# A change to a kernel

A Trainium2 kernel in raw Bass. Each change is traced through the code before it is run; then its result is given, and at the end why.

## The inputs

The reference program's inputs, by name, type and shape:

~~~text
L0_attn_x: float32 [8, 1024, 512]
L0_attn_Wq: float32 [512, 512]
L0_attn_bq: float32 [512]
L0_attn_Wk: float32 [512, 512]
L0_attn_bk: float32 [512]
L0_attn_Wv: float32 [512, 512]
L0_attn_bv: float32 [512]
L0_attn_q_conv: float32 [512, 4]
L0_attn_k_conv: float32 [512, 4]
L0_attn_v_conv: float32 [512, 4]
L0_attn_Wa: float32 [512, 16]
L0_attn_ba: float32 [16]
L0_attn_Wb: float32 [512, 16]
L0_attn_bb: float32 [16]
L0_attn_Wg: float32 [512, 512]
L0_attn_bg: float32 [512]
L0_attn_gn_scale: float32 [512]
L0_attn_gn_bias: float32 [512]
L0_attn_Wo: float32 [512, 512]
L0_attn_bo: float32 [512]
L0_ffn_W_r: float32 [512, 512]
L0_ffn_W_k: float32 [512, 512]
L0_ffn_W_v: float32 [512, 512]
L0_ffn_mu_r: float32 [512]
L0_ffn_mu_k: float32 [512]
~~~

## The kernel

This version passes the check below. Parts that the changes do not touch are left out, as marked.

~~~python
from contextlib import ExitStack
import concourse.bass as bass
from concourse import mybir
F32 = mybir.dt.float32
F32R = mybir.dt.float32r
ALU = mybir.AluOpType
ACT = mybir.ActivationFunctionType
P = 128
C = 512
KT = C // P
B, S = 8, 1024
TOK = 512
# ... lines 13 to 42 left out
def ffn_phase(nc, tag, src, dst, w_dram, mu_dram):
    with ExitStack() as ctx:
# ... lines 45 to 95 left out
        def _(sp):
# ... lines 97 to 105 left out
            def slot(t, ahead, last=False):
                sp.wait_ge(out_ready, t)
                sp.dma_start(xres[:], src[t, :, :, :]).then_inc(xres_loaded, 16)
                if ahead:
                    load_x(t + 2)
                if last:
                    for m in range(KT):
                        if m < KT - 1:
                            sp.wait_ge(out_piece, m + 1)
                        else:
                            sp.wait_ge(out_ready, t + 1)
                        sp.dma_start(dst[t, :, m, :], out[:, m, :]).then_inc(stored, 16)
                else:
                    sp.wait_ge(out_ready, t + 1)
                    sp.dma_start(dst[t, :, :, :], out[:]).then_inc(stored, 16)
            load_x(1)
            with sp.Fori(0, NT - 2) as t:
# ... lines 123 to 127 left out
        def _(dve):
# ... lines 129 to 185 left out
            def slot(t, ahead, first=False):
                if ahead:
                    centre(t + 1)
                mix_rest(t, "k", 1)
                if first:
                    weight_low("v", 0)
                    weight_low("v", 1)
                if ahead:
                    deviations(t + 1)
                    normalise(t + 1)
                act_rest(t, 0)
                if ahead:
                    differ(t + 1)
                act_rest(t, 1)
                if ahead:
                    mixes(t + 1, "r", 0)
                act_rest(t, 2)
                act_rest(t, 3)
                if ahead:
                    mix_rest(t + 1, "r", 0)
                if ahead == 2:
                    sums(t + 2)
                if ahead:
                    mixes(t + 1, "k", 1)
                for m in range(KT):
                    dve.wait_ge(v_done, KT * t + m + 1)
                    dve.wait_ge(gated, KT * t + m + 1)
                    nc.vector.scalar_tensor_tensor(out=gate[:, m, :], in0=ring[(8 + m) % 6][:], scalar=0.5,
                                                   in1=gate[:, m, :], op0=ALU.mult, op1=ALU.mult).then_inc(v_used, 1)
# ... lines 215 to 281 left out
            with dve.Fori(1, NT - 2) as t:
# ... lines 283 to 286 left out
        def _(pool):
# ... lines 288 to 292 left out
            def slot(t, more):
                if more:
                    squares(t + 1)
                pool.wait_ge(xres_loaded, 16 * t + 16)
                pool.wait_ge(stored, 16 * t)
                for m in range(KT):
                    pool.wait_ge(v_used, KT * t + m + 1)
                    added = nc.gpsimd.tensor_tensor(out[:, m, :], gate[:, m, :], xres[:, m, :], ALU.add)
                    if m == KT - 1:
                        added.then_inc(out_ready, 1)
                    elif not more:
                        added.then_inc(out_piece, 1)
            build_identity(nc, pool, ident[:], ident_step)
            with pool.Fori(0, NT - 1) as t:
# ... lines 307 to 309 left out
        def _(act):
# ... lines 311 to 336 left out
            def slot(t, more):
                if more:
                    square(t + 1)
                for m in range(3):
                    gates(t, m)
                gates(t, 3)
                if more:
                    deviation(t + 1)
                activated(t, 0)
                activated(t, 1)
                activated(t, 2)
                activated(t, 3)
                if more:
                    high(t + 1, "r", 0)
                if more:
                    high(t + 1, "k", 1)
# ... lines 353 to 377 left out
            with act.Fori(0, NT - 1) as t:
# ... lines 379 to 381 left out
        def _(pe):
# ... lines 383 to 431 left out
            def slot(t, more, first=False):
                if first:
                    first_r()
                else:
                    if more:
                        mean(t + 1)
                    for m in range(KT):
                        project(t, "r", 0, m, r_done)
                project(t, "k", 1, 0, k_done)
                if more:
                    var(t + 1)
                project(t, "k", 1, 1, k_done)
                if more:
                    spread_rstd(t + 1)
                for m in range(2, KT):
                    project(t, "k", 1, m, k_done)
                pe.wait_ge(w_split["v"], 2)
                pe.wait_ge(gated, KT * t + KT)
                pe.wait_ge(relued, KT * t + 2)
                for k in range(2):
                    pe.wait_ge(act_low, KT * t + k + 1)
                    for m in range(KT):
                        product(nc, ring[(8 + m) % 6][:], *W["v"], m, act_h, act_l, tiles=(k,))
                pe.wait_ge(act_low, KT * t + KT)
                for m in range(KT):
                    product(nc, ring[(8 + m) % 6][:], *W["v"], m, act_h, act_l, tiles=(2, 3)).then_inc(v_done, 1)
# ... lines 458 to 462 left out
            with pe.Fori(1, NT - 1) as t:
                slot(t, True)
            slot(NT - 1, False)
def attn_in_phase(nc, tag, src, streams, coeffs, last_decay, gate_dram, w_dram, wab_dram, bias_dram, ab_bias_dram, conv_dram):
    with ExitStack() as ctx:
# ... lines 468 to 541 left out
        def _(sp):
# ... lines 543 to 564 left out
            def slot(pair, s, ahead):
                t = pair * 4 + s
                if ahead:
                    load_x(t + 2)
                for j in range(3):
                    sp.wait_ge(silued, 12 * t + 4 * j + 4)
                    store_stream(t, j)
                    if j == 1:
                        sp.wait_ge(ends_ready, t + 1)
                        store_rows(pair, s, K_DECAY, decay, 2 * H)
                        sp.dma_start(last_decay.rearrange("h g n -> (h g) n")[:, bass.ds(t * CPT, CPT)],
                                     gamma_end[2 * H:3 * H, :]).then_inc(coeff_stored, 16)
                sp.wait_ge(gate_ready, KT * t + 2 * KT)
                sp.dma_start(gate_dram[bass.ds(t, 1), :, :, :].rearrange("a p k n -> (a p) k n"), gate[:]).then_inc(gate_stored, 16)
                sp.wait_ge(norm_ready, t + 1)
                store_rows(pair, s, K_QNORM, inv_norm, 2 * H)
                store_rows(pair, s, K_KNORM, inv_norm, 3 * H)
                sp.wait_ge(beta_scaled, t + 1)
                store_rows(pair, s, K_BETA, beta, 3 * H)
                sp.wait_ge(gamma_scaled, t + 1)
                store_rows(pair, s, K_QDECAY, gamma_norm, 2 * H)
                store_rows(pair, s, K_KDECAY, gamma_norm, 3 * H)
            load_x(1)
            with sp.Fori(0, PAIRS - 1) as pair:
                for s in range(4):
                    slot(pair, s, True)
            for s in range(4):
                slot(PAIRS - 1, s, s < 2)
# ... lines 593 to 597 left out
        def _(dve):
# ... lines 599 to 699 left out
            def slot(t, s, ahead):
                mask_tails(t)
                if ahead:
                    centre(t + 1)
                for u in (0, 1, 3, 4):
                    convolve(t, u)
                decays(t)
                if ahead == 2:
                    sums(t + 2)
                convolve(t, 6)
                if ahead:
                    deviations(t + 1)
                convolve(t, 7)
                if ahead:
                    normalise(t + 1)
                convolve(t, 9)
                if ahead:
                    low(t + 1, 1 - s)
                convolve(t, 10)
                norms(t)
# ... lines 720 to 733 left out
            with dve.Fori(0, NT // 2 - 1) as r:
# ... lines 735 to 739 left out
        def _(pool):
# ... lines 741 to 749 left out
            def convolve(t, u):
                at = P_STEPS * (P_UNITS * t + u // 3)
                pad, out = padded[2], conv[2]
                def turn():
                    pool.sem_inc(pool_turns, 1)
# ... lines 755 to 767 left out
            def slot(t, more):
                pool.wait_ge(tails_masked, t + 1)
                if more:
                    squares(t + 1)
                for u in (2, 5, 8, 11):
                    convolve(t, u)
# ... lines 774 to 776 left out
            with pool.Fori(0, NT - 1) as t:
# ... lines 778 to 780 left out
        def _(act):
# ... lines 782 to 787 left out
            def high(t, s):
                act.wait_ge(norm_step, t + 1)
                if not isinstance(t, int) or t > 1:
# ... lines 791 to 823 left out
            def slot(t, s, more):
                if more:
                    act.wait_ge(heads_summed, 8 * t)
                    square(t + 1)
                for u in range(12):
                    shift(t, u)
                    if u > 1:
                        silu(t, u - 2, more)
                    if u == 4:
                        act.wait_ge(ab_done, t + 1)
                        act.wait_ge(coeff_stored, COEFF_DMAS * t)
                        nc.scalar.activation(alpha[HROWS, :], ps_ab[HROWS, :], ACT.Sigmoid,
                                             bias=ab_bias[HROWS, :]).then_inc(alpha_ready, 1)
                        nc.scalar.activation(beta[HROWS, :], ps_ab[BROWS, :], ACT.Sigmoid,
                                             bias=ab_bias[BROWS, :]).then_inc(beta_ready, 1)
                    if more and u == 7:
                        deviation(t + 1)
                    if more and u == 10:
                        high(t + 1, 1 - s)
                act.wait_ge(heads_summed, 8 * t + 8)
                nc.scalar.activation(inv_norm[HROWS, :], ps_rows[HROWS, :], ACT.Sqrt).then_inc(rooted, 1)
                silu(t, 10, more)
                act.wait_ge(gate_stored, 16 * t)
                act.wait_ge(w_split["g"], 1)
                for m in range(KT):
                    if m == 2:
                        silu(t, 11, more)
                    act.wait_ge(group_done, 16 * t + 12 + m + 1)
                    nc.scalar.activation(gate[:, m, :], ring[m][:], ACT.Silu, bias=bias[:, 3, m:m + 1]).then_inc(gate_ready, 1)
# ... lines 853 to 856 left out
            act.sem_inc(gate_ready, KT)
# ... lines 858 to 863 left out
            with act.Fori(0, NT // 2 - 1) as r:
# ... lines 865 to 869 left out
        def _(pe):
# ... lines 871 to 889 left out
            def slot(t, s, more):
                pe.wait_ge(x_low, t + 1)
                pe.wait_ge(beta_ready, t)
                pe.wait_ge(ab_split, 1)
                product(nc, ps_ab[:], wab_h, wab_l, 0, xh[s], xl[s]).then_inc(ab_done, 1)
                for u in range(16):
                    j, m = divmod(u, KT)
                    if m == 0:
                        pe.wait_ge(w_split["qkvg"[j]], 1)
                    if more and u == 1:
                        mean(t + 1)
                    if u < 4:
                        pe.wait_ge(gate_ready, KT * t + u + 1)
                    else:
                        pe.wait_ge(biased, 12 * t + u - 3)
                    product(nc, ring[u % 4][:], *W["qkvg"[j]], m, xh[s], xl[s]).then_inc(group_done, 1)
                    if u == 5:
                        pe.wait_ge(heads_selected, 1)
                    if 5 <= u < 13:
                        head_sums(t, u - 5)
                    if more and u == 7:
                        var(t + 1)
                    if more and u == 11:
                        spread_rstd(t + 1)
# ... lines 914 to 917 left out
            with pe.Fori(0, NT // 2 - 1) as r:
# ... lines 919 to 924 left out
PAIRS = B // 2
# ... lines 926 to 930 left out
    return np.stack([np.tile(k, (1, G)) for k in kinds], axis=1).astype(np.float32)
def recurrence_phase(nc, tag, streams, coeffs, last_decay, masks_dram, o_all, parts):
    with ExitStack() as ctx:
        def sb(name, shape, dt=F32):
            return ctx.enter_context(nc.sbuf_tensor(f"{tag}_{name}", shape, dt))
        def pb(name, width):
            t = ctx.enter_context(nc.psum_tensor(f"{tag}_ps_{name}", [P, G * width * CH], F32))
            return t[:].rearrange("p (g w i) -> p g w i", g=G, i=CH)
        def sem(name):
            return nc.alloc_semaphore(f"{tag}_{name}")
        tile = [P, G, CH]
        pair = [P, 2, G, CH]
        flat = "p g i -> p (g i)"
        masks = sb("masks", [P, 3, G * CH])
        early = [sb(f"early{s}", [P, 4, 2, KT, CH]) for s in range(2)]
        k_in = [sb(f"k_in{s}", [P, 2, KT, CH]) for s in range(2)]
        qkv = [sb(f"qkv{s}", [P, 2, 3, KT, CH]) for s in range(2)]
        late = [sb(f"late{s}", [P, 2, 2, KT, CH]) for s in range(2)]
        end_decay = sb("end_decay", [P, KT, B, NCH])
        qk_pe = sb("qk_pe", [P, 2, 2, KT, CH])
        kb = sb("kb", tile)
        dmat, d_norm, kb_t = sb("dmat", tile), sb("d_norm", pair), sb("kb_t", tile)
        d_pair, gqk = sb("d_pair", pair), sb("gqk", pair)
        kwp_next = [sb(f"kwp_next{s}", pair) for s in range(PAIRS)]
        kwp = sb("kwp", pair)
        a_pair, a_in_t, a2_t = sb("a_pair", pair), sb("a_in_t", tile), sb("a2_t", tile)
        tg = sb("tg", pair)
        tf, f_t = sb("tf", pair), sb("f_t", tile)
        yf, f2_t = sb("yf", pair), sb("f2_t", tile)
        f4_t, y2, inv_t = sb("f4_t", tile), sb("y2", tile), sb("inv_t", tile)
        state = sb("state", [P, B, KT, CH])
        state_t, s_decayed = sb("state_t", tile), sb("s_decayed", tile)
        z_t, z, u = sb("z_t", tile), sb("z", tile), sb("u", tile)
        ps_scores, ps_a, ps_tg, ps_f, ps_f2 = pb("scores", 2), pb("a", 2), pb("tg", 2), pb("f", 2), pb("f2", 2)
        ps_end = pb("end", 2)
        ps_chain = pb("chain", 4)
        stat_done = sem("stat_done")
        masks_loaded, state_zero, pe_turns, sp_turns = sem("masks_loaded"), sem("state_zero"), sem("pe_turns"), sem("sp_turns")
        early_loaded, late_loaded = [sem("early0"), sem("early1")], [sem("late0"), sem("late1")]
        qk_loaded, end_loaded = sem("qk"), sem("end_loaded")
        kb_ready, dmat_ready, dnorm_ready = sem("kb"), sem("dmat"), sem("dnorm")
        dpair_ready, kbt_ready, gqk_ready, kw_ready = sem("dpair"), sem("kbt"), sem("gqk"), sem("kw")
        scores_done, apair_ready, aint_ready, pt_ready, t2_ready = (
            sem("scores_done"), sem("apair"), sem("aint"), sem("pt"), sem("t2"))
        a_squared, a2t_ready, g_ready = sem("a_squared"), sem("a2t"), sem("g")
        tg_done, tf_ready, ft_ready = sem("tg_done"), sem("tf"), sem("ft")
        f_squared, y1_ready, f2t_ready, f2_ready = sem("f_squared"), sem("y1"), sem("f2t"), sem("f2")
        f2_squared, f4t_ready, y2_ready = sem("f2_squared"), sem("f4t"), sem("y2r")
        f4_done, inv_ready = sem("f4_done"), sem("inv")
        state_t_ready, sdec_ready, kwp_ready = sem("state_t"), sem("sdec"), sem("kwp")
# ... lines 981 to 986 stand in the diff
        def sequences(t):
            return t.rearrange("p (b g) i -> p b (g i)", b=2)
        def state_of(p):
            return state[:, 2 * p:2 * p + 2].rearrange("p b g i -> p (b g) i")
        def chunk_rows(p, c):
            return streams.rearrange("(b c) p f -> b c p f", c=NCH)[2 * p:2 * p + 2, bass.ds(c, 1), :, :].rearrange("b c p f -> p (b c) f")
        def coeff_rows(h, p, c, first, n):
            rows = coeffs[p, bass.ds(c, 1), first:first + n, :, h * KT:(h + 1) * KT, :]
            return rows.rearrange("a k b g i -> (a k b) (g i)").unsqueeze(0).to_broadcast([HD, 2 * n, KT * CH])
        def load_late(eng, p, c, s):
            for h in range(HG):
                eng.dma_start(late[s][h * HD:(h + 1) * HD].rearrange("p k b g i -> p (k b) (g i)"),
                              coeff_rows(h, p, c, K_QDECAY, 2)).then_inc(late_loaded[s], 16)
            eng.dma_start(qkv[s][:].rearrange("p b s g i -> p b (s g i)"), chunk_rows(p, c)).then_inc(late_loaded[s], 16)
        def load_qk(eng, p, c):
            eng.dma_start(qk_pe[:].rearrange("p b s g i -> p b (s g i)"),
                          chunk_rows(p, c)[:, :, 0:2 * KT * CH]).then_inc(qk_loaded, 16)
        block = ctx.enter_context(nc.Block())
        @block.sync
        def _(sp):
            def load_early(p, c, s):
                for h in range(HG):
                    sp.dma_start(early[s][h * HD:(h + 1) * HD].rearrange("p k b g i -> p (k b) (g i)"),
                                 coeff_rows(h, p, c, K_DECAY, 4)).then_inc(early_loaded[s], 16)
                sp.dma_start(k_in[s][:].rearrange("p b g i -> p b (g i)"),
                             chunk_rows(p, c)[:, :, NK_ * KT * CH:(NK_ + 1) * KT * CH]).then_inc(early_loaded[s], 16)
            load_early(0, 0, 0)
            load_early(1, 0, 1)
            for m in (2, 3, 4):
                if m < 4:
                    sp.wait_ge(scores_done, m - 1)
                    load_qk(sp, m - 1, 0)
                sp.wait_ge(dnorm_ready, m - 1)
                load_early(m % PAIRS, m // PAIRS, m % 2)
            def slot(p, c):
                n = c * PAIRS + p
                more = (lambda ahead: not isinstance(n, int) or n + ahead < STEPS)
                if more(3):
                    sp.wait_ge(scores_done, n + 3)
                    sp.sem_inc(sp_turns, 1)
                    load_qk(sp, (p + 3) % PAIRS, c + (p + 3) // PAIRS)
                elif n + 3 == STEPS:
                    sp.wait_ge(qk_loaded, 16 * STEPS)
                    sp.sem_inc(qk_loaded, 16)
                if more(2):
                    sp.wait_ge(zt_ready, n + 1)
                    sp.sem_inc(sp_turns, 1)
                    load_late(sp, (p + 2) % PAIRS, c + (p + 2) // PAIRS, p % 2)
                if more(5):
                    sp.wait_ge(dnorm_ready, n + 4)
                    sp.sem_inc(sp_turns, 1)
                    load_early((p + 5) % PAIRS, c + (p + 5) // PAIRS, (p + 1) % 2)
            with sp.Fori(0, NCH - 2) as c:
                for p in range(PAIRS):
                    slot(p, c)
            for c in (NCH - 2, NCH - 1):
                for p in range(PAIRS):
                    slot(p, c)
        @block.gpsimd
        def _(pool):
            mul = ALU.mult
            def scale(m, s, loads):
                pool.wait_ge(early_loaded[s], EARLY_LOADS * loads)
                if not isinstance(m, int) or m > 0:
                    pool.wait_ge(scores_done, m)
                    pool.wait_ge(kbt_ready, m)
                nc.gpsimd.tensor_tensor(kb[:], k_in[s][:].rearrange("p b g i -> p (b g) i"),
                                        early[s][:, K_BETA].rearrange("p b g i -> p (b g) i"), mul).then_inc(kb_ready, 1)
            def scale_more(m, s, s4):
                pool.wait_ge(dmat_ready, m + 1)
                if not isinstance(m, int) or m > 0:
                    pool.wait_ge(pt_ready, m)
                nc.gpsimd.tensor_tensor(d_norm[:], dmat[:].unsqueeze(1).to_broadcast(pair),
                                        early[s][:, K_QNORM:K_KNORM + 1].rearrange("p k b g i -> p k (b g) i"),
                                        mul).then_inc(dnorm_ready, 1)
                pool.wait_ge(dnorm_ready, m + 1)
                if not isinstance(m, int) or m > 0:
                    pool.wait_ge(apair_ready, m)
                nc.gpsimd.tensor_tensor(d_pair[:], d_norm[:, 1].unsqueeze(1).to_broadcast(pair),
                                        masks[:, IN_BLOCK:OFF_BLOCK + 1, :].rearrange("p w (g i) -> p w g i", i=CH),
                                        mul).then_inc(dpair_ready, 1)
                pool.wait_ge(kbt_ready, m + 1)
                if not isinstance(m, int) or m > 3:
                    pool.wait_ge(kwp_ready, m - 3)
                nc.gpsimd.tensor_tensor(kwp_next[s4][:, 0], kb_t[:], dmat[:, :, CH - 1:CH].to_broadcast(tile), mul).then_inc(kw_ready, 1)
            def first_inverse(m):
                pool.wait_ge(apair_ready, m + 1)
                if not isinstance(m, int) or m > 0:
                    pool.wait_ge(tf_ready, m)
# ... lines 1076 to 1082 stand in the diff
            def decay_qk(m, s, loads):
                pool.wait_ge(late_loaded[s], LATE_LOADS * loads)
                if not isinstance(m, int) or m > 0:
                    pool.wait_ge(read_done, m)
                nc.gpsimd.tensor_tensor(gqk[:].rearrange("p w (b g) i -> p w b (g i)", b=2),
# ... lines 1088 to 1093 stand in the diff
            scale(1, 1, 1)
            first_inverse(0)
            scale_more(1, 1, 1)
            decay_qk(0, 0, 1)
            first_inverse(1)
            scale(2, 0, 2)
            scale_more(2, 0, 2)
            pool.wait_ge(state_zero, 1)
            pool.wait_ge(end_loaded, 16 * HG)
            def slot(p, c):
                n = c * PAIRS + p
                more = (lambda ahead: not isinstance(n, int) or n + ahead < STEPS)
                if more(3):
                    scale(n + 3, (p + 1) % 2, c * 2 + (p + 3) // 2 + 1)
                elif n + 3 == STEPS:
                    pool.sem_inc(kb_ready, 1)
                if more(2):
                    first_inverse(n + 2)
                decay_state(n, p, c)
                if more(1):
                    decay_qk(n + 1, (p + 1) % 2, c * 2 + (p + 1) // 2 + 1)
                if more(3):
                    scale_more(n + 3, (p + 1) % 2, (p + 3) % PAIRS)
            with pool.Fori(0, NCH - 1) as c:
                for p in range(PAIRS):
                    slot(p, c)
            for p in range(PAIRS):
                slot(p, NCH - 1)
        @block.vector
        def _(dve):
            tr = nc.vector.transpose
            def scans(m, s, loads):
                dve.wait_ge(early_loaded[s], EARLY_LOADS * loads)
                if not isinstance(m, int) or m > 0:
                    dve.wait_ge(kw_ready, m)
                    dve.wait_ge(dnorm_ready, m)
                nc.vector.tensor_tensor_scan(dmat[:].rearrange(flat), early[s][:, K_DECAY].rearrange("p b g i -> p (b g i)"),
                                             masks[:, DELTA, :], 0.0, ALU.mult, ALU.add).then_inc(dmat_ready, 1)
                dve.wait_ge(kb_ready, m + 1)
                tr(kb_t[:], kb[:]).then_inc(kbt_ready, 1)
            def triangles(m, s):
                dve.wait_ge(scores_done, m + 1)
                dve.wait_ge(dpair_ready, m + 1)
                if not isinstance(m, int) or m > 0:
                    dve.wait_ge(a_squared, m)
                    dve.wait_ge(g_ready, m)
                    dve.wait_ge(t2_ready, m)
                nc.vector.tensor_tensor(a_pair[:], ps_scores[:, :, 1, :].unsqueeze(1).to_broadcast(pair), d_pair[:],
                                        ALU.mult).then_inc(apair_ready, 1)
                dve.wait_ge(apair_ready, m + 1)
                tr(a_in_t[:], a_pair[:, 0]).then_inc(aint_ready, 1)
                dve.wait_ge(kw_ready, m + 1)
# ... lines 1146 to 1158 stand in the diff
                dve.wait_ge(zt_ready, n + 1)
                dve.wait_ge(solved, n)
                tr(z[:], z_t[:]).then_inc(z_ready, 1)
            def after_a(m):
                dve.wait_ge(a_squared, m + 1)
                if not isinstance(m, int) or m > 0:
                    dve.wait_ge(tg_done, m)
                    dve.wait_ge(tf_ready, m)
                tr(a2_t[:], ps_a[:, :, 0, :]).then_inc(a2t_ready, 1)
                nc.vector.tensor_tensor(tg[:, 1], a_pair[:, 1], ps_a[:, :, 1, :], ALU.subtract).then_inc(g_ready, 1)
            def after_f(m):
# ... lines 1170 to 1176 stand in the diff
                dve.wait_ge(tg_done, m + 1)
                dve.wait_ge(t2_ready, m + 1)
                dve.wait_ge(g_ready, m + 1)
                if not isinstance(m, int) or m > 0:
                    dve.wait_ge(f_squared, m)
                    dve.wait_ge(y1_ready, m)
                nc.vector.tensor_tensor(tf[:], tg[:], both(ps_tg), ALU.add).then_inc(tf_ready, 1)
                dve.wait_ge(tf_ready, m + 1)
                tr(f_t[:], tf[:, 1]).then_inc(ft_ready, 1)
            def after_f2(m):
                dve.wait_ge(f2_squared, m + 1)
                if not isinstance(m, int) or m > 0:
                    dve.wait_ge(f4_done, m)
                tr(f4_t[:], ps_f2[:, :, 1, :]).then_inc(f4t_ready, 1)
                dve.wait_ge(y1_ready, m + 1)
                if not isinstance(m, int) or m > 0:
                    dve.wait_ge(inv_ready, m)
# ... lines 1194 to 1211 stand in the diff
                last.then_inc(stat_done, 1)
            scans(0, 0, 1)
            triangles(0, 0)
            scans(1, 1, 1)
            after_a(0)
            triangles(1, 1)
            after_tg(0)
            after_a(1)
            scans(2, 0, 2)
            after_f(0)
            after_tg(1)
            after_f2(0)
            turn_state(0, 0)
            def slot(p, c):
                n = c * PAIRS + p
                more = (lambda ahead: not isinstance(n, int) or n + ahead < STEPS)
                if more(2):
                    triangles(n + 2, (p + 2) % PAIRS)
                inverse(n)
                residual(n, p, c * 2 + p // 2 + 1)
                if more(2):
                    after_a(n + 2)
                else:
                    first_stats(0, range(2) if more(1) else range(2, KT))
                if more(1):
                    after_f(n + 1)
                if more(3):
                    scans(n + 3, (p + 1) % 2, c * 2 + (p + 3) // 2 + 1)
                if more(2):
                    after_tg(n + 2)
                if more(1):
                    after_f2(n + 1)
                    turn_state(n + 1, (p + 1) % PAIRS)
                    new_state(n, p)
            with dve.Fori(0, NCH - 1) as c:
                for p in range(PAIRS):
                    slot(p, c)
            for p in range(PAIRS):
                slot(p, NCH - 1)
# ... lines 1251 to 1257 stand in the diff
            def update(n):
                act.wait_ge(solved, n + 1)
                act.wait_ge(wrote, n)
                nc.scalar.activation(u[:], ps_end[:, :, 1, :], ACT.Copy).then_inc(u_ready, 1)
            def output(n, p, c):
                act.wait_ge(wrote, n + 1)
                nc.scalar.activation(o_all[:, 2 * p:2 * p + 2, :, bass.ds(c * CH, CH)],
                                     ps_chain[:, :, 1, :].rearrange("p (b g) i -> p b g i", b=2), ACT.Copy).then_inc(o_ready, 1)
            def write_terms(m, s):
                if not isinstance(m, int) or m > 0:
                    act.wait_ge(wrote, m)
# ... lines 1269 to 1274 stand in the diff
            for h in range(HG):
                act.dma_start(end_decay[h * HD:(h + 1) * HD].rearrange("p g b c -> p (g b c)"),
                              last_decay[h].rearrange("g n -> (g n)").unsqueeze(0).to_broadcast([HD, B * NCH * KT])).then_inc(end_loaded, 16)
            load_late(act, 1, 0, 1)
            write_terms(0, 0)
            f_square(0)
            def slot(p, c):
                n = c * PAIRS + p
                more = not isinstance(n, int) or n + 1 < STEPS
                if more:
                    f_square(n + 1)
                update(n)
                output(n, p, c)
                if more:
                    write_terms(n + 1, (p + 1) % PAIRS)
            with act.Fori(0, NCH - 1) as c:
                for p in range(PAIRS):
                    slot(p, c)
            for p in range(PAIRS):
                slot(p, NCH - 1)
        @block.tensor
        def _(pe):
            def per_head(out, lhs_t, rhs, done, firsts=(0,)):
                pe.sem_inc(pe_turns, 1)
                for g in range(G):
                    for h in range(HG):
                        rows = slice(h * HD, (h + 1) * HD)
# ... lines 1302 to 1379 stand in the diff
            return ctx.enter_context(nc.sbuf_tensor(f"{tag}_{name}", shape, dt))
        def sem(name):
            return nc.alloc_semaphore(f"{tag}_{name}")
        RING = 7
        XS = 6
        w_hi, w_lo = sb("w_hi", [P, KT, C], F32R), sb("w_lo", [P, KT, C], F32R)
        gate = [sb(f"gate{s}", [P, KT, TOK]) for s in range(2)]
        high = [sb(f"high{s}", [P, KT, TOK], F32R) for s in range(2)]
        low = [sb(f"low{s}", [P, KT, TOK], F32R) for s in range(2)]
        x = sb("x", [P, XS, TOK])
        vec = sb("vec", [P, 3, KT])
        head_mean = sb("head_mean", [P, P])
        moments = sb("moments", [P, KT, 2])
        head = sb("head", [P, KT, 2])
        m2, var, std, rstd, mu_scale = (sb(n, [P, KT]) for n in ("m2", "var", "std", "rstd", "mu_scale"))
        scale, shift = sb("scale", [P, B, KT]), sb("shift", [P, B, KT])
        ps_head = ctx.enter_context(nc.psum_tensor(f"{tag}_ps_head", [P, TOK], F32))
        ring = [ctx.enter_context(nc.psum_tensor(f"{tag}_ring{n}", [P, TOK], F32)) for n in range(RING)]
        w_loaded, w_split, ready, pool_step = sem("w_loaded"), sem("w_split"), sem("ready"), sem("pool_step")
        gate_loaded = [sem("gate_loaded0"), sem("gate_loaded1")]
        vec_loaded = sem("vec_loaded")
        gate0_loaded = [sem(f"gate0_loaded{j}") for j in range(2)]
        x_loaded, stored = [sem(f"x_loaded{s}") for s in range(XS)], [sem(f"stored{s}") for s in range(XS)]
        stat_step, partial_done, head_summed, rooted, scaled = (
            sem("stat_step"), sem("partial_done"), sem("head_summed"), sem("rooted"), sem("scaled"))
        normed, gated, high_ready, low_ready = sem("normed"), sem("gated"), sem("high_ready"), sem("low_ready")
        projected, added = sem("projected"), sem("added")
        def o_tile(t):
            return o_all[:, t // TPB, :, t % TPB * TOK:(t % TPB + 1) * TOK]
        block = ctx.enter_context(nc.Block())
        @block.sync
        def _(sp):
            def load_gate(t):
                sp.dma_start(gate[t % 2][:], gate_dram[t, :, :, :]).then_inc(gate_loaded[t % 2], 16)
            def load_x(n):
                sp.dma_start(x[:, n % XS, :], src[n // KT, :, n % KT, :]).then_inc(x_loaded[n % XS], 16)
            sp.dma_start(vec[:], vec_dram).then_inc(vec_loaded, 16)
            sp.dma_start(x[:, 0:KT, :], wo_dram).then_inc(w_loaded, 16)
            for j in range(2):
                sp.dma_start(gate[0][:, 2 * j:2 * j + 2, :], gate_dram[0, :, 2 * j:2 * j + 2, :]).then_inc(gate0_loaded[j], 16)
            load_gate(1)
            for n in range(KT, XS):
                load_x(n)
            sp.wait_ge(w_split, 2)
            for n in range(KT):
                load_x(n)
            sp.wait_ge(gated, KT)
            load_gate(2)
            for n in range(KT * NT):
                if n % KT == 0 and n // KT + 3 < NT:
                    sp.wait_ge(gated, n + 2 * KT)
# ... lines 1431 to 1439 left out
        def _(dve):
            STEPS = 11
# ... lines 1442 to 1445 left out
            def aggregate(b):
                if b > 0:
                    dve.wait_ge(partial_done, (KT - 1) * b)
                    dve.wait_ge(stat_step, STEPS * b + 1)
# ... lines 1450 to 1453 left out
                dve.wait_ge(stat_step, STEPS * b + 2)
                nc.vector.tensor_tensor(m2[:], moments[:, :, 0], moments[:, :, 0], ALU.mult).then_inc(stat_step, 1)
                dve.wait_ge(stat_step, STEPS * b + 3)
                nc.vector.tensor_tensor(moments[:, :, 1], moments[:, :, 1], m2[:], ALU.add).then_inc(stat_step, 1)
            def head_variance(b):
                dve.wait_ge(head_summed, b + 1)
                nc.vector.tensor_copy(head[:].rearrange("p g s -> p (g s)"), ps_head[:, 0:2 * KT]).then_inc(stat_step, 1)
                dve.wait_ge(stat_step, STEPS * b + 5)
                nc.vector.tensor_tensor(m2[:], head[:, :, 0], head[:, :, 0], ALU.mult).then_inc(stat_step, 1)
                dve.wait_ge(stat_step, STEPS * b + 6)
                nc.vector.tensor_tensor(var[:], head[:, :, 1], m2[:], ALU.subtract).then_inc(stat_step, 1)
                dve.wait_ge(stat_step, STEPS * b + 7)
                nc.vector.tensor_scalar_add(var[:], var[:], 1e-5).then_inc(stat_step, 1)
            def head_scale(b):
                dve.wait_ge(rooted, b + 1)
                nc.vector.reciprocal(rstd[:], std[:]).then_inc(stat_step, 1)
                dve.wait_ge(stat_step, STEPS * b + 9)
                nc.vector.tensor_tensor(scale[:, b, :], rstd[:], vec[:, 0, :], ALU.mult).then_inc(stat_step, 1)
                dve.wait_ge(stat_step, STEPS * b + 10)
                nc.vector.tensor_tensor(mu_scale[:], head[:, :, 0], scale[:, b, :], ALU.mult).then_inc(stat_step, 1)
                dve.wait_ge(stat_step, STEPS * b + 11)
# ... lines 1475 to 1487 left out
            dve.sem_inc(stat_step, 1)
# ... lines 1489 to 1599 left out
def macaron_block(nc, x, masks, ffn_w, ffn_mu, attn_w, wab, attn_bias, ab_bias, taps, wo, out_vec, out):
# ... lines 1601 to 1604 left out
    coeffs = nc.dram_tensor("coeffs", [PAIRS, NCH, 6, 2, H, CH], F32).ap()
# ... lines 1606 to 1653 left out
~~~

## The check

Each version is built for the chip and then run in the instruction-level simulator with its race detector on. The run must end, and the outputs must be finite and agree with the reference within bounds. A version can fail by a data race, a semaphore race, a deadlock, NaN or inf, wrong values, a read of memory that it has not written, or a refusal by the build. The simulator fills memory that was never written with NaN and refuses most reads of bytes that still belong to an earlier tile. The race detector takes semaphore waits and drains, with what follows from them, as order. Queue order serves between TensorE's matmuls and transposes, except in the row-tile case below; on another engine it does not order a compute instruction's write after an earlier compute instruction's read, whatever the distance. It also counts as data races, when nothing orders them, two engines on one PSUM bank and 32-partition quadrant, reads included; two matmuls from different row tiles of one tiling mode into one bank and quadrant; and two Pool instructions in which different Q7 cores both read or both write the same 16 partitions, the cores being counted from each operand's start partition. A wait on an engine's compute instruction covers its earlier compute instructions. Most reads of SBUF or PSUM bytes last written under another tensor's name are refused, padding included.

## Change 1, to the kernel above

~~~diff
--- before.py
+++ after.py
@@ -981,6 +981,7 @@
         read_done, zt_ready, z_ready = sem("read_done"), sem("zt"), sem("zr")
         solved, u_ready, wrote, o_ready, state_ready = sem("solved"), sem("ur"), sem("wrote"), sem("o"), sem("state_new")
         STEPS = NCH * PAIRS
+        Y2_0, GQK_0, STATE_0, O_0, FT_0, F2_0, F2T_0, Z_0, U_0 = 2, 2, 3, 3, 1, 1, 1, 2, 2
         EARLY_LOADS, LATE_LOADS = 16 * (HG + 1), 16 * (HG + 1)
         def both(bank):
             return bank[:, :, 0:2, :].rearrange("p g w i -> p w g i")
@@ -1076,7 +1077,7 @@
                 nc.gpsimd.tensor_tensor(tg[:, 0], masks[:, DELTA, :].rearrange("p (g i) -> p g i", i=CH), a_pair[:, 0],
                                         ALU.subtract).then_inc(t2_ready, 1)
             def decay_state(n, p, c):
-                pool.wait_ge(state_ready, n)
+                pool.wait_ge(state_ready, STATE_0 + n)
                 nc.gpsimd.tensor_tensor(s_decayed[:].rearrange("p (b g) i -> p b g i", b=2), state[:, 2 * p:2 * p + 2],
                                         end_decay[:, :, 2 * p:2 * p + 2, bass.ds(c, 1)].rearrange("p g b c -> p b g c")
                                         .to_broadcast([P, 2, KT, CH]), mul).then_inc(sdec_ready, 1)
@@ -1088,6 +1089,7 @@
                                         qkv[s][:, :, NQ:NK_ + 1].rearrange("p b w g i -> p w b (g i)"),
                                         late[s][:].rearrange("p w b g i -> p w b (g i)"),
                                         mul).then_inc(gqk_ready, 1)
+            pool.sem_inc(gqk_ready, GQK_0)
             scale(0, 0, 1)
             pool.wait_ge(masks_loaded, 16)
             scale_more(0, 0, 0)
@@ -1146,13 +1148,13 @@
                 nc.vector.tensor_tensor(kwp_next[s][:, 1], ps_scores[:, :, 0, :], d_norm[:, 0], ALU.mult).then_inc(pt_ready, 1)
             def inverse(n):
                 dve.wait_ge(f4_done, n + 1)
-                dve.wait_ge(y2_ready, n + 1)
+                dve.wait_ge(y2_ready, Y2_0 + n + 1)
                 dve.wait_ge(solved, n)
                 nc.vector.tensor_tensor(inv_t[:], y2[:], ps_end[:, :, 0, :], ALU.add).then_inc(inv_ready, 1)
             def residual(n, p, loads):
                 dve.wait_ge(late_loaded[p % 2], LATE_LOADS * loads)
                 dve.wait_ge(read_done, n + 1)
-                dve.wait_ge(z_ready, n)
+                dve.wait_ge(z_ready, Z_0 + n)
                 nc.vector.tensor_tensor(z_t[:].rearrange("p (b g) i -> p b g i", b=2), qkv[p % 2][:, :, NV],
                                         ps_chain[:, :, 2, :].rearrange("p (b g) i -> p b g i", b=2),
                                         ALU.subtract).then_inc(zt_ready, 1)
@@ -1170,7 +1172,7 @@
                 dve.wait_ge(f_squared, m + 1)
                 if not isinstance(m, int) or m > 0:
                     dve.wait_ge(f2_squared, m)
-                    dve.wait_ge(y2_ready, m)
+                    dve.wait_ge(y2_ready, Y2_0 + m)
                 nc.vector.tensor_tensor(yf[:, 0], tf[:, 0], ps_f[:, :, 0, :], ALU.subtract).then_inc(y1_ready, 1)
                 tr(f2_t[:], ps_f[:, :, 1, :]).then_inc(f2t_ready, 1)
             def after_tg(m):
@@ -1194,18 +1196,23 @@
                 nc.vector.tensor_tensor(y2[:], yf[:, 0], ps_f2[:, :, 0, :], ALU.add).then_inc(y2_ready, 1)
             def turn_state(n, p):
                 if not isinstance(n, int) or n > 1:
-                    dve.wait_ge(state_ready, n - 1)
+                    dve.wait_ge(state_ready, STATE_0 + n - 1)
                     dve.wait_ge(read_done, n)
                 tr(state_t[:], state_of(p)).then_inc(state_t_ready, 1)
             def new_state(n, p):
-                dve.wait_ge(o_ready, n + 1)
+                dve.wait_ge(wrote, n + 1)
                 dve.wait_ge(sdec_ready, n + 1)
                 nc.vector.tensor_tensor(state_of(p), s_decayed[:], ps_chain[:, :, 0, :], ALU.add).then_inc(state_ready, 1)
             nc.vector.memset(state[:], 0.0).then_inc(state_zero, 1)
+            dve.sem_inc(y2_ready, Y2_0)
+            dve.sem_inc(state_ready, STATE_0)
+            dve.sem_inc(ft_ready, FT_0)
+            dve.sem_inc(f2t_ready, F2T_0)
+            dve.sem_inc(z_ready, Z_0)
             dve.wait_ge(masks_loaded, 16)
             dve.wait_ge(state_zero, 1)
             def first_stats(b, gs):
-                dve.wait_ge(o_ready, STEPS - PAIRS + b // 2 + 1)
+                dve.wait_ge(o_ready, O_0 + STEPS - PAIRS + b // 2 + 1)
                 for g in gs:
                     for half in range(TPB):
                         last = nc.vector.bn_stats(parts[:, g, half, :], o_all[:, b, g, half * TOK:(half + 1) * TOK])
@@ -1251,7 +1258,7 @@
         @block.scalar
         def _(act):
             def f_square(m):
-                act.wait_ge(f2t_ready, m + 1)
+                act.wait_ge(f_squared, m + 1)
                 if not isinstance(m, int) or m > 0:
                     act.wait_ge(f2_squared, m)
                 nc.scalar.activation(yf[:, 1], ps_f[:, :, 1, :], ACT.Copy).then_inc(f2_ready, 1)
@@ -1269,6 +1276,9 @@
                 act.wait_ge(kw_ready, m + 1)
                 act.wait_ge(pt_ready, m + 1)
                 nc.scalar.activation(kwp[:], kwp_next[s][:], ACT.Copy).then_inc(kwp_ready, 1)
+            act.sem_inc(f2_ready, F2_0)
+            act.sem_inc(u_ready, U_0)
+            act.sem_inc(o_ready, O_0)
             load_qk(act, 0, 0)
             act.dma_start(masks[:], masks_dram).then_inc(masks_loaded, 16)
             load_late(act, 0, 0, 0)
@@ -1302,78 +1312,77 @@
                         last = nc.tensor.matmul(out(rows, g), lhs_t(rows, g), rhs(rows, g), start=g in firsts,
                                                 stop=True, skip_group_check=True)
                 last.then_inc(done, 1)
-            def scores(m):
-                if isinstance(m, int) and m < 3:
-                    pe.wait_ge(qk_loaded, 16 * (m + 1))
-                    pe.wait_ge(kb_ready, m + 1)
+            def scores(r):
+                if isinstance(r, int) and r < 4:
+                    pe.wait_ge(qk_loaded, 16 * r)
+                    pe.wait_ge(kb_ready, r)
                 per_head(lambda r, g: ps_scores[r, g, :, :], lambda r, g: kb[r, g, :],
                          lambda r, g: qk_pe[r, g // KT, :, g % KT, :], scores_done)
-            def a_square(m):
-                pe.wait_ge(aint_ready, m + 1)
+            def a_square(r):
+                pe.wait_ge(aint_ready, r)
                 per_head(lambda r, g: ps_a[r, g, :, :], lambda r, g: a_in_t[r, g, :], lambda r, g: a_pair[r, :, g, :], a_squared)
-            def blocks(m):
-                pe.wait_ge(t2_ready, m + 1)
-                pe.wait_ge(g_ready, m + 1)
+            def blocks(r):
+                pe.wait_ge(t2_ready, r)
+                pe.wait_ge(g_ready, r)
                 per_head(lambda r, g: ps_tg[r, g, :, :], lambda r, g: a2_t[r, g, :], lambda r, g: tg[r, :, g, :], tg_done)
-            def f_square(m):
-                pe.wait_ge(ft_ready, m + 1)
-                if not isinstance(m, int) or m > 0:
-                    pe.wait_ge(f2_ready, m)
+            def f_square(r):
+                pe.wait_ge(ft_ready, r)
                 per_head(lambda r, g: ps_f[r, g, :, :], lambda r, g: f_t[r, g, :], lambda r, g: tf[r, :, g, :], f_squared)
-            def f_fourth(m):
-                pe.wait_ge(f2_ready, m + 1)
-                if not isinstance(m, int) or m < STEPS - 2:
-                    pe.wait_ge(qk_loaded, 16 * (m + 3))
+            def f_fourth(r, more=True):
+                pe.wait_ge(f2_ready, r)
+                pe.wait_ge(f2t_ready, r)
+                if more:
+                    pe.wait_ge(qk_loaded, 16 * (r + 1))
                 per_head(lambda r, g: ps_f2[r, g, :, :], lambda r, g: f2_t[r, g, :], lambda r, g: yf[r, :, g, :], f2_squared)
-            def inverse(n):
-                pe.wait_ge(y2_ready, n + 1)
+            def inverse(r):
+                pe.wait_ge(y2_ready, r)
+                pe.wait_ge(gqk_ready, r)
                 per_head(lambda r, g: ps_end[r, g, 0, :], lambda r, g: f4_t[r, g, :], lambda r, g: y2[r, g, :], f4_done)
-            def from_state(n):
-                pe.wait_ge(gqk_ready, n + 1)
-                if isinstance(n, int) and n == 0:
-                    pe.wait_ge(state_t_ready, 1)
-                pe.wait_ge(state_ready, n)
+            def from_state(r):
+                pe.wait_ge(state_ready, r)
+                pe.wait_ge(o_ready, r)
                 per_head(lambda r, g: ps_chain[r, g, 1:3, :], lambda r, g: state_t[r, g, :], lambda r, g: gqk[r, :, g, :],
                          read_done, firsts=(0, KT))
-            def solve(n):
-                pe.wait_ge(z_ready, n + 1)
+            def solve(r):
+                pe.wait_ge(z_ready, r)
                 per_head(lambda r, g: ps_end[r, g, 1, :], lambda r, g: inv_t[r, g, :], lambda r, g: z[r, g, :], solved)
-            def into_state(n):
-                pe.wait_ge(u_ready, n + 1)
-                if not isinstance(n, int) or n + 3 < STEPS:
-                    pe.wait_ge(kb_ready, n + 4)
+            def into_state(r, more=True):
+                pe.wait_ge(u_ready, r)
+                if more:
+                    pe.wait_ge(kb_ready, r + 1)
                 per_head(lambda r, g: ps_chain[r, g, 0:2, :], lambda r, g: u[r, g, :], lambda r, g: kwp[r, :, g, :], wrote,
                          firsts=())
-            scores(0)
-            a_square(0)
+            scores(1)
+            a_square(1)
             pe.wait_ge(pt_ready, 1)
-            scores(1)
-            blocks(0)
-            a_square(1)
-            f_square(0)
+            scores(2)
             blocks(1)
-            f_fourth(0)
+            a_square(2)
+            f_square(2)
+            blocks(2)
+            f_fourth(2)
             pe.wait_ge(state_t_ready, 1)
-            def slot(n):
-                more = (lambda ahead: not isinstance(n, int) or n + ahead < STEPS)
-                if more(2):
-                    scores(n + 2)
-                inverse(n)
-                from_state(n)
-                if more(2):
-                    a_square(n + 2)
-                if more(1):
-                    f_square(n + 1)
-                solve(n)
-                if more(2):
-                    blocks(n + 2)
-                if more(1):
-                    f_fourth(n + 1)
-                into_state(n)
-            with pe.Fori(0, STEPS - 2) as n:
-                slot(n)
-            slot(STEPS - 2)
-            slot(STEPS - 1)
+            pe.wait_ge(kb_ready, 3)
+            def slot(r):
+                newest, middle = not isinstance(r, int) or r <= STEPS, not isinstance(r, int) or r <= STEPS + 1
+                if newest:
+                    scores(r)
+                inverse(r)
+                from_state(r)
+                if newest:
+                    a_square(r)
+                if middle:
+                    f_square(r)
+                solve(r)
+                if newest:
+                    blocks(r)
+                if middle:
+                    f_fourth(r, newest)
+                into_state(r, newest)
+            with pe.Fori(3, STEPS + 1) as r:
+                slot(r)
+            slot(STEPS + 1)
+            slot(STEPS + 2)
 def attn_out_phase(nc, tag, o_all, parts, gate_dram, src, dst, wo_dram, vec_dram):
     with ExitStack() as ctx:
         def sb(name, shape, dt=F32):
~~~

### Trace

1. Hunks in order.
 - Names: nine offsets added, Y2_0=2, GQK_0=2, STATE_0=3, O_0=3, FT_0=1, F2_0=1, F2T_0=1, Z_0=2, U_0=2.
 - Pool: `decay_state` waits STATE_0 + n; `sem_inc(gqk_ready, GQK_0)` added.
 - DVE `inverse`, `residual`, `after_f`, `turn_state`: waits on y2_ready, z_ready and state_ready shifted.
 - DVE `new_state`: waits on `wrote` in place of `o_ready`. It touches ps_chain column block 0 and state.
 - DVE start: five sem_incs; `first_stats` shifted by O_0.
 - ACT `f_square`: waits on `f_squared` in place of `f2t_ready`. It touches ps_f and yf.
 - ACT start: sem_incs on f2_ready, u_ready, o_ready.
 - PE: every helper takes r, waits rewritten, `f2t_ready` and `o_ready` waits added, Fori(3, STEPS+1) and two trailing slots.

2. Do the PE trips match? The old loop ran n = 0..STEPS-3, then STEPS-2 and STEPS-1. The end of Fori is exclusive, as the trailing integer slots show. The new loop runs r = 3..STEPS, then STEPS+1 and STEPS+2. With r = n+3 these are the same steps. `newest` is r <= STEPS, which is n+2 < STEPS. `middle` is r <= STEPS+1, which is n+1 < STEPS. Both guards agree with the old ones.

3. Do the shifted values match, at r = 3 (n = 0)?
 - inverse: y2_ready 3 = 2 + 1, gqk_ready 3 = 2 + 1.
 - from_state: state_ready 3 = 3 + 0, o_ready 3 = 3 + 0.
 - a_square (m = 2): aint 3. blocks: t2 and g 3.
 - f_square (m = 1): ft_ready 3 = 1 + 2. f_fourth: f2 and f2t 3 = 1 + 2.
 - solve: z_ready 3 = 2 + 1. into_state: u_ready 3 = 2 + 1, kb_ready 4.
 
 A middle trip, r = 10 (n = 7): state_ready 10 means 7 states written, and ft_ready 10 means nine f transposes, m = 8. All hold.

4. Prologue: scores(1) waits qk 16 and kb 1; scores(2) waits 32 and 2. `f_square(2)` is m = 0, ft_ready 2 = 1 + 1. `f_fourth(2)` waits f2 2 and f2t 2, each 1 + 1, and qk_loaded 48, as before. `a_square(2)` and `blocks(2)` are m = 1. The first symbolic scores, at r = 3, has qk 48 and kb 3 behind it.

5. Could the last trips hang? At r = STEPS, f_fourth waits qk_loaded 16*(STEPS+1). The old symbolic m = STEPS-2 asked for the same value, and `sp.sem_inc(qk_loaded, 16)` supplies the excess. into_state asks kb_ready STEPS+1, supplied by `pool.sem_inc(kb_ready, 1)`. At STEPS+1 both are skipped through `newest`. In from_state, o_ready r needs output(n-1), which needs `wrote` n, already issued by into_state(n-1). There is no cycle.

6. Do the preset increments let a wait be met by the wrong increment? Each sits on the engine that makes the later increments of that semaphore, ahead of them: DVE for y2, state, ft, f2t, z; ACT for f2, u, o; Pool for gqk. Every printed user of a shifted count off PE carries the offset: DVE after_f and inverse (y2), residual (z), turn_state (state), first_stats (o), and Pool decay_state (state). The remaining f2t user on ACT is removed. `dve.wait_ge(o_ready, n + 1)` is removed too. No unshifted user is left in the printed lines.

7. ACT f_square: does it still stay off the ps_f bank while DVE reads? Size first. The heads are multiplied with `rows` of HD partitions, giving CH output partitions, and the DVE transposes work only as 32×32 blocks, so CH = 32 fits. G = 2*KT = 8, since `p (b g) i` fills it with b = 2. ps_f is 8*2*32 = 512 fp32 = 2048 bytes, one whole bank. Six such tensors plus ps_chain at two banks fill the eight banks.

8. The readers of that bank after f_squared m+1:
 - DVE after_f: `dve.wait_ge(f_squared, m + 1)`, then the subtract from ps_f[:, :, 0, :], then `tr(f2_t[:], ps_f[:, :, 1, :]).then_inc(f2t_ready, 1)`.
 - ACT: `act.wait_ge(f_squared, m + 1)`, then `activation(yf[:, 1], ps_f[:, :, 1, :], ACT.Copy)`.
 
 Formerly ACT waited for f2t_ready m+1, which covers both DVE reads. Now both engines are released by the same matmul. All 128 partitions are read by each, so every quadrant is shared. The Trainium skill, PSUM page, states that a ScalarE read with a VectorE read on one bank and quadrant raises PSUM_COLLISION, even on disjoint columns.

9. Does another chain order them at m = 0? ACT before the read has write_terms(0, 0), whose printed waits are kw_ready 1 and pt_ready 1, both from scaling and triangles. Neither follows after_f(0). In the other direction, DVE after_f(0) passes only f_squared 1, scans(2, 0, 2) waits on kb_ready, kw_ready, dnorm_ready and early loads, none set by ACT f_square(0). f2_ready 2 is awaited only by PE f_fourth(2), whose f2_squared is consumed by after_f2(0), after the reads. Nothing orders the pair.

10. In the loop, m = n+1: ACT waits f2_squared n+1 and f_squared n+2. DVE after_f(n+1) waits f2_squared n+1 and y2_ready for n+1. These cover only the preceding step. The pair is unordered on every trip.

11. new_state: `dve.wait_ge(wrote, n + 1)` then a read of ps_chain[:, :, 0, :]. ACT output(n): `act.wait_ge(wrote, n + 1)` then a read of ps_chain[:, :, 1, :]. ps_chain is [g, 4, 32], 1024 fp32, g 0-3 in one bank and g 4-7 in the next, so column blocks 0 and 1 share both banks. sdec_ready comes from Pool and does not follow output(n). With o_ready gone, this second pair of reads is unordered as well.

12. Are the PE overwrites still held? ps_f is rewritten by f_square(r) after f2_ready and f2t_ready in the previous f_fourth. ps_chain is rewritten by from_state after state_ready and o_ready. These close; the write side was repaired, only read against read was opened.

13. Weighing: values, counts, bounds and termination hold. No operand shape or memory changes, so no build refusal is indicated. The unordered ACT and DVE reads of the ps_f bank come first, at m = 0, and repeat each step; the ps_chain pair follows in the first slot. The check counts reads against reads on one bank and quadrant. The forecast is a data race, a PSUM bank conflict between ScalarE and VectorE.

Verdict before the run: it fails with a data race (chance of passing: 4 in 100).

### Result

The version failed with a data race.

~~~text
PsumBankConflict: PSUM bank conflict (core 0): Activation READ(rec_ps_f) and the earlier DVE READ(rec_ps_f) both use PSUM bank 3, partitions 0-31, and nothing orders them: the earlier instruction is DVE instruction #1444 and engine Activation is only synchronized with DVE instructions through #1438.
Prior Instruction I-5323 : DVE StreamTranspose out=[dt.float32@rec_f2_t_set:[[256, 128], [1, 256]]] in=[dt.float32@rec_ps_f_set+32:[[512, 128], [64, 8], [1, 32]]]  update:S[rec_f2t]++1
Current Instruction I-5788 : ACT Activation wait:S[rec_f_squared]>=1 out=[dt.float32@rec_yf_set+256:[[512, 128], [1, 256]]] in=[dt.float32@rec_ps_f_set+32:[[512, 128], [64, 8], [1, 32]], 0, 1, 0] func=ActivationFunctionType.Copy  update:S[rec_f2]++1
~~~

## Trying a fix

Steps 8 to 10 found it: DVE I-5323 and Activation I-5788 both read `rec_ps_f`, bank 3, and `rec_f_squared` covers DVE only through #1438, not #1444. ACT needs `f2t_ready` with `F2T_0`. Step 11's `ps_chain` pair needs `o_ready` with `O_0` on DVE.

~~~diff
--- before.py
+++ after.py
@@ -1201,5 +1201,5 @@
                 tr(state_t[:], state_of(p)).then_inc(state_t_ready, 1)
             def new_state(n, p):
-                dve.wait_ge(wrote, n + 1)
+                dve.wait_ge(o_ready, O_0 + n + 1)
                 dve.wait_ge(sdec_ready, n + 1)
                 nc.vector.tensor_tensor(state_of(p), s_decayed[:], ps_chain[:, :, 0, :], ALU.add).then_inc(state_ready, 1)
@@ -1259,5 +1259,5 @@
         def _(act):
             def f_square(m):
-                act.wait_ge(f_squared, m + 1)
+                act.wait_ge(f2t_ready, F2T_0 + m + 1)
                 if not isinstance(m, int) or m > 0:
                     act.wait_ge(f2_squared, m)
~~~

`F2T_0 + m + 1` is reached only after DVE's transpose, which also covers its subtract, so both `ps_f` reads precede ACT's copy. `O_0 + n + 1` places `output(n)` before the DVE read of `ps_chain`. Both orders stood in the passing kernel, so no cycle appears. The offsets are the main risk: omitting either would release one step early. A preset or rewritten PE wait could still hide a fault, but the counts agree, so a pass is likely. Chance of passing: 93 in 100.

The patched version passed the check.

The pass confirms both restored orders together; neither hunk ran alone, and the patched version was not run on a chip. The patch cures the fault. It gives up the change's two direct waits, and with them the overlap of reads in one bank. PE's added `f2t_ready` waits are now implied by `f2_ready`, and its `o_ready` waits by `state_ready` from r = 4 on; at r = 3 the preset `O_0` on ACT meets the `o_ready` wait. The forecast's "omitting either would release one step early" holds for `F2T_0` = 1; without `O_0` = 3 it is three.

## Why change 1 failed

The rule that decides the case is in the check and on the Trainium skill's PSUM page: two engines may not use one bank and quadrant at once, reads included. Before the change `act.wait_ge(f2t_ready, m + 1)` and `dve.wait_ge(o_ready, n + 1)` kept the pairs apart. The page measured ScalarE-read with VectorE-read raising `PSUM_COLLISION` and mostly returning wrong data, so on a chip reads that overlap in time can give wrong results, and the run can end with an error status. This kernel on a chip: not run.

The trace in hindsight. The forecast was right. Step 8 decided it, and step 9 closed the other chains at m = 0, the trip in the message.

Recounted: 512 fp32 fills one bank, and `ps_f` is fourth in the allocation, matching bank 3. G = 8 and CH = 32 were inferred in step 7 from shapes, and the message's `[64, 8], [1, 32]` confirms them.

Step 11's second fault, `new_state` against `output` on `ps_chain`, also stands in the code. The first run stopped before it could report that pair, and the patched version mends it together with the first. The first run tested only part of the counts of steps 3 to 6. The patched version keeps them and ran to the end, which bears them out.

To carry over. When a wait on another engine's reader is replaced by a wait on the matmul that feeds both, check whether the two engines read the same PSUM bank and quadrant. Guarding TensorE's next write to that bank does not order the two reads.
